# A change to a kernel

A Trainium2 kernel in raw Bass. Each change is traced through the code before it is run; then its result is given, and at the end why.

## The inputs

From the reference program:

~~~python
kernel_name = 'mk_adj_preln_d1_adj_r2_a637f5'
_drawn_inputs = setup_inputs
def setup_inputs(seed: int=0):
    np.random.seed(seed)
    _w = jnp.asarray
    def _rec_inputs():
        import jax
        import jax.numpy as jnp
        _gk = jax.random.key(seed)
        x = -0.0005207 + 1.001 * jax.random.normal(jax.random.fold_in(_gk, 1), (4096, 256), jnp.float32)
        _a = jax.random.bernoulli(jax.random.fold_in(_gk, 2), 0.00390625, (4096, 4096))
        _af = _a.astype(jnp.float32)
        adj = _af
        return (x, adj)
    x, adj = _rec_inputs()
    def _L0_gnn_setup():
        import jax, jax.numpy as jnp
        import numpy as np
        N = 2048
        INPUT_DIM = 256
        KEY_DIM = 64
        OUT_DIM = 256
        N_HEADS = 8
        IDENTITY_BIAS = 0.01
        MASK_VAL = 1e+16
        def _xavier(key, shape, gain=np.sqrt(2.0)):
            std = gain * np.sqrt(2.0 / (shape[-2] + shape[-1]))
            return jax.random.normal(key, shape, dtype=jnp.float32) * np.float32(std)
        key = jax.random.key(seed)
        kx, ka, kk, kq, kv, ko = jax.random.split(key, 6)
        node_matrix = jax.random.normal(kx, (N, INPUT_DIM), dtype=jnp.float32)
        adjacency_matrix = jax.random.bernoulli(ka, 0.01, (N, N)).astype(jnp.float32)
        Wks = _xavier(kk, (N_HEADS, INPUT_DIM, KEY_DIM))
        Wqs = _xavier(kq, (N_HEADS, INPUT_DIM, KEY_DIM))
        Wvs = _xavier(kv, (N_HEADS, INPUT_DIM, KEY_DIM))
        Wo = _xavier(ko, (N_HEADS, KEY_DIM, OUT_DIM))
        return {'node_matrix': node_matrix, 'adjacency_matrix': adjacency_matrix, 'Wks': Wks, 'Wqs': Wqs, 'Wvs': Wvs, 'Wo': Wo}
    _L0_gnn_all = _L0_gnn_setup()
    _L0_gnn_in = {k: v for k, v in _L0_gnn_all.items() if k in ('Wks', 'Wqs', 'Wvs', 'Wo')}
    del _L0_gnn_all
    return {'x': x, 'adj': adj, 'L0_gnn_Wks': _L0_gnn_in['Wks'], 'L0_gnn_Wqs': _L0_gnn_in['Wqs'], 'L0_gnn_Wvs': _L0_gnn_in['Wvs'], 'L0_gnn_Wo': _L0_gnn_in['Wo']}
def setup_inputs(seed=0):
    import zlib
    import numpy as np
    out = dict(_drawn_inputs(seed))
    spreads = {}
    factors = {}
    for name, (base, spread) in spreads.items():
        noise = np.random.default_rng([zlib.crc32(name.encode()), seed]).standard_normal(out[name].shape)
        drawn = base * np.exp(spread * noise) if base else spread * noise
        out[name] = jnp.asarray(drawn.astype(out[name].dtype))
    for name, factor in factors.items():
        out[name] = (out[name] * factor).astype(out[name].dtype)
    return out
~~~

## The kernel

This version passes the check below. Lines that stand in the diff are not repeated here, as marked.

~~~python
from contextlib import ExitStack
import concourse.bass as bass
from concourse import mybir
from concourse.alu_op_type import AluOpType as ALU
ACT = mybir.ActivationFunctionType
AX_X = mybir.AxisListType.X
F32 = mybir.dt.float32
F32R = mybir.dt.float32r
BF16 = mybir.dt.bfloat16
N, D, HEADS, KD = 4096, 256, 8, 64
P = 128
DC = D // P
GROUP = 4
GROUPS = HEADS // GROUP
QT = 2
QW = QT * P
PAIRS = N // QW
STEPS = PAIRS * GROUP
MT = N // P
SLOT = 1024
SPT = N // SLOT
SLOTS = QT * SPT
TS = MT // 2
# ... lines 24 to 29 stand in the diff
MASK_VAL = 1e16
LOWEST = -3.0e38
PLAN = [1, 2, 3, 4, 5, 6, 7, None]
QUERY_AT = 3
START = 1
def count(i, h, per, extra):
    return i * (GROUP * per) + (h * per + extra)
# ... lines 37 to 197 stand in the diff
                body(i, h, True, True)
        for h in range(GROUP):
            body(PAIRS - 1, h, h + 1 < GROUP, h + 2 < GROUP)
    with nc.Block() as block:
        @block.sync
        def _(sp):
            def load_hq(i):
                sp.dma_start(hq[:, :, :], hT[:, :, bass.ds(i * QW, QW)]).then_inc(hq_in, 16)
            def load_base(i):
                sp.dma_start(acc[:, :, :], base[bass.ds(i * QW, QW), :].rearrange("(a p) d -> p a d", p=P)).then_inc(base_in, 16)
# ... lines 208 to 214 stand in the diff
                sp.wait_ge(q_proj, count(i, 4, 1, 0))
                load_hq(i + 1)
                store(i)
                load_base(i + 1)
            store(PAIRS - 1)
# ... lines 220 to 245 stand in the diff
                pe.wait_ge(q_lo, count(i, h, 1, 0))
# ... lines 247 to 254 stand in the diff
                    pe.wait_ge(q_hi, count(i, h, 1, 1))
                    pe.wait_ge(q_lo, count(i, h, 1, 1))
                if not (first and j < 2):
                    pe.wait_ge(slot_masked, count(i, h, SLOTS, j - 1))
# ... lines 259 to 265 stand in the diff
                if s % 4 == 0:
                    pe.wait_ge(probs_ready, count(i, h, SLOTS, SPT + s // 4 + 1))
                pe.wait_ge(pt_dve if s % 2 else pt_act, count(i, h, TS // 2, s // 2 + START))
                for a in range(2):
                    for q in range(QT):
                        col = (2 * s + a) * P
                        last = nc.tensor.transpose(psT[s % 2][:, a * QW + q * P:a * QW + (q + 1) * P],
                                                   S[:, h % 2, q, col:col + P], ident[:, :])
                last.then_inc(transposed, 1)
            def values(i, h, s):
                pe.wait_ge(pt_dve if s % 2 else pt_act, count(i, h, TS // 2, s // 2 + 1 + START))
                if s == 0:
                    pe.wait_ge(o_ready, count(i, h, 1, START))
                for a in range(2):
                    last = nc.tensor.matmul(psO[a * KD:(a + 1) * KD, 0:QW], V[:, 2 * s + a, h * KD:(h + 1) * KD],
                                            PT[:, s % RING, a * QW:(a + 1) * QW], start=(s == 0), stop=(s == TS - 1))
                last.then_inc(pt_free, 1)
            def project(i, h, nxt2):
                pe.wait_ge(o_ready, count(i, h, 1, 1 + START))
                pe.wait_ge(head_added, count(i, h, 1, START))
                if nxt2:
                    pe.wait_ge(q_lo, count(i, h, 1, 3))
                for q in range(QT):
                    last = nc.tensor.matmul(psP[:, q * D:(q + 1) * D], O[:, q * P:(q + 1) * P], wo[:, h, :], start=True, stop=True)
                last.then_inc(projected, 1)
            def step(i, h, nxt, nxt2):
                i1, h1 = (i, h + 1) if h + 1 < GROUP else (i + 1, 0)
                i2, h2 = (i, h + 2) if h + 2 < GROUP else (i + 1, h + 2 - GROUP)
                for c, j in enumerate(PLAN):
                    if nxt and j is not None:
                        scores(i1, h1, j)
                    transposes(i, h, 2 * c)
                    if c:
                        values(i, h, 2 * c - 2)
# ... lines 300 to 325 stand in the diff
                part = S[:, h % 2, q, k * SLOT:(k + 1) * SLOT]
                nc.scalar.activation(part, part, ACT.Exp, bias=negm[:, h % 2, q:q + 1],
                                     accum_out=sums[:, h % 2, q, k:k + 1]).then_inc(probs_ready, 1)
            def step(i, h, nxt, nxt2):
                i1, h1 = (i, h + 1) if h + 1 < GROUP else (i + 1, 0)
                i2, h2 = (i, h + 2) if h + 2 < GROUP else (i + 1, h + 2 - GROUP)
                for c in range(TS // 2):
                    s = 2 * c
                    act.wait_ge(transposed, count(i, h, TS, s + 1))
                    act.wait_ge(pt_free, count(i, h, TS, s + 1))
                    nc.scalar.activation(PT[:, s % RING, :], psT[0][:, :], ACT.Copy).then_inc(pt_act, 1)
                    if c % 2 == 0 and c < 6:
# ... lines 338 to 344 stand in the diff
                    exps(i1, h1, 1, 0)
# ... lines 346 to 365 stand in the diff
                    dve.wait_ge(bias_ready, i * QT + (q + 1))
                wait_apart(dve, scores_ready, count(i, h, SLOTS, j + 1), dve_passed)
                part = S[:, h % 2, q, k * SLOT:(k + 1) * SLOT]
                nc.vector.tensor_tensor_reduce(out=part, in0=psS[j % 2][:, :], in1=B[:, q, k * SLOT:(k + 1) * SLOT],
                                               scale=SCALE, scalar=LOWEST, op0=ALU.add, op1=ALU.max,
                                               accum_out=mx[:, h % 2, q, k:k + 1]).then_inc(slot_masked, 1)
                if k == SPT - 1:
                    dve.wait_ge(slot_masked, count(i, h, SLOTS, j + 1))
                    own = S[:, h % 2, q, bass.ds(i * QW + q * P, P)]
                    nc.vector.tensor_tensor(own, own, diag[:, :], ALU.add)
                    nc.vector.tensor_reduce(negm[:, h % 2, q:q + 1], mx[:, h % 2, q, :], AX_X, ALU.max,
                                            negate=True).then_inc(row_ready, 1)
            def denominators(i, h):
                dve.wait_ge(probs_ready, count(i, h, SLOTS, SLOTS))
                nc.vector.tensor_reduce(den[:, :], sums[:, h % 2, :, :], AX_X, ALU.add).then_inc(summed, 1)
                dve.wait_ge(summed, count(i, h, 1, 1))
                nc.vector.reciprocal(rden[:, :], den[:, :]).then_inc(den_ready, 1)
            def add_head(i, h):
                dve.wait_ge(projected, count(i, h, 1, 1 + START))
                dve.wait_ge(den_ready, count(i, h, 1, 1))
                if h == 0:
                    dve.wait_ge(base_in, i * 16 + 16)
                else:
                    dve.wait_ge(head_added, count(i, h, 1, START))
                if h == GROUP - 1:
                    dve.wait_ge(stored, i * 16 + 16 * START)
                dst = res if h == GROUP - 1 else acc
                for q in range(QT):
                    last = nc.vector.scalar_tensor_tensor(out=dst[:, q, :], in0=psP[:, q * D:(q + 1) * D],
                                                          scalar=rden[:, q:q + 1], in1=acc[:, q, :],
                                                          op0=ALU.mult, op1=ALU.add)
                last.then_inc(head_added, 1)
            def step(i, h, nxt, nxt2):
                i1, h1 = (i, h + 1) if h + 1 < GROUP else (i + 1, 0)
                i2, h2 = (i, h + 2) if h + 2 < GROUP else (i + 1, h + 2 - GROUP)
                for c, j in enumerate(PLAN):
                    if nxt and j is not None:
                        mask(i1, h1, j)
                    s = 2 * c + 1
# ... lines 405 to 420 stand in the diff
            steps(dve, step)
def build(nc, x, adj, Wk, Wq, Wv, Wo, out):
    hT = nc.dram_tensor("hT_scratch", [P, DC, N], F32, kind="Internal").ap()
    partial = nc.dram_tensor("partial_scratch", [N, D], F32, kind="Internal").ap()
    with ExitStack() as ctx:
        def sb(name, shape, dt=F32):
            return ctx.enter_context(nc.sbuf_tensor(name, shape, dt))
        def sem(name):
            return ctx.enter_context(nc.semaphore(name))
        K2 = sb("K2", [P, GROUP, N], F32R)
        V = sb("V", [P, MT, GROUP * KD])
# ... lines 432 to 441 stand in the diff
        res = sb("res", [P, QT, D])
        ident = sb("ident", [P, P])
        notI = sb("notI", [P, P], BF16)
        diag = sb("diag", [P, P])
        mx = sb("mx", [P, 2, QT, SPT])
        negm = sb("negm", [P, 2, QT])
        sums = sb("sums", [P, 2, QT, SPT])
        den = sb("den", [P, QT])
        rden = sb("rden", [P, QT])
        stats = sb("stats", [P, 2, CH // P, 6])
        mv = sb("mv", [P, 2, CH // P, 2])
        rstd = sb("rstd", [P, 2, CH // P])
        half = sb("half", [P, CH // P])
        psS = [ctx.enter_context(nc.psum_tensor(f"psS{j}", [P, SLOT], F32)) for j in range(2)]
        psT = [ctx.enter_context(nc.psum_tensor(f"psT{j}", [P, BANK], F32)) for j in range(2)]
# ... lines 457 to 467 stand in the diff
            def _(pool):
                nc.gpsimd.memset(ident[:, :], 0.0).then_inc(ones_set, 1)
                nc.gpsimd.memset(notI[:, :], 1.0).then_inc(ones_set, 1)
                nc.gpsimd.memset(diag[:, :], 0.0).then_inc(ones_set, 1)
                pool.wait_ge(ones_set, 3)
                for m, fill in ((ident, 1.0), (notI, 0.0), (diag, IDENTITY_BIAS)):
# ... lines 474 to 485 stand in the diff
    from concourse.bass_utils import run_bass_kernel_spmd
    nc = bacc.Bacc("TRN2", target_bir_lowering=False, num_devices=1)
    arrays, args = {}, []
    for name, a in (("x", x), ("adj", adj), ("Wk", L0_gnn_Wks), ("Wq", L0_gnn_Wqs), ("Wv", L0_gnn_Wvs), ("Wo", L0_gnn_Wo)):
        a = np.ascontiguousarray(a)
        arrays[f"in_{name}"] = a
        args.append(nc.dram_tensor(f"in_{name}", a.shape, mybir.dt.from_np(a.dtype), kind="ExternalInput").ap())
    out = nc.dram_tensor("out", [N, D], F32, kind="ExternalOutput").ap()
    build(nc, *args, out)
    r = run_bass_kernel_spmd(nc, [arrays], core_ids=[0])
    return r.results[0]["out"]
~~~

## The check

Each version is built for the chip and then run in the instruction-level simulator with its race detector on. The run must end, and the outputs must be finite and agree with the reference within bounds. A version can fail by a data race, a semaphore race, a deadlock, NaN or inf, wrong values, a read of memory that it has not written, or a refusal by the build. The simulator fills memory that was never written with NaN and refuses most reads of bytes that still belong to an earlier tile.

## Change 1, to the kernel above

~~~diff
--- before.py
+++ after.py
@@ -24,6 +24,8 @@
 RING = 4
 BANK = 512
 CH = 512
+CR = CH // P
+NC = N // CH
 EPS = 1e-5
 SCALE = float(KD) ** -0.5
 IDENTITY_BIAS = 0.01
@@ -37,161 +39,38 @@
 def wait_apart(engine, sem, value, passed):
     engine.wait_ge(sem, value)
     engine.sem_inc(passed, 1)
-def blk_norm(nc, sem, x, hT, xb, stats, mv, rstd, half, hb, psT, ident):
-    NB = N // CH
-    R = CH // P
-    x_v = x.rearrange("(n r p) d -> n p r d", p=P, r=R)
-    x_in = [sem(f"x_in{b}") for b in range(2)]
-    h_out = [sem(f"h_out{b}") for b in range(2)]
-    consts, stat1, aggr, var_ready, rstd_ready = (sem(s) for s in ("n_consts", "n_stat1", "n_aggr", "n_var", "n_rstd"))
-    normed, x_transposed, h_ready, passed = sem("normed"), sem("x_transposed"), sem("h_ready"), sem("n_passed")
-    with nc.Block() as block:
-        @block.sync
-        def _(sp):
-            def load(n, b):
-                sp.dma_start(xb[b], x_v[bass.ds(n, 1), :, :, :].rearrange("a p r d -> p (a r) d")).then_inc(x_in[b], 16)
-            load(0, 0)
-            load(1, 1)
-            with sp.Fori(0, NB // 2 - 1) as i:
-                for b in range(2):
-                    sp.wait_ge(x_transposed, i * 2 + b + 1)
-                    load(i * 2 + (b + 2), b)
-        @block.gpsimd
-        def _(pool):
-            with pool.Fori(0, NB // 2) as i:
-                for b in range(2):
-                    pool.wait_ge(var_ready, i * 2 + (b + 1))
-                    nc.gpsimd.tensor_tensor(rstd[:, b, :], mv[:, b, :, 1], half[:, :], ALU.pow).then_inc(rstd_ready, 1)
-        @block.vector
-        def _(dve):
-            nc.vector.memset(half[:, :], -0.5).then_inc(consts, 1)
-            dve.wait_ge(consts, 1)
-            with dve.Fori(0, NB // 2) as i:
-                for b in range(2):
-                    dve.wait_ge(x_in[b], i * 16 + 16)
-                    for r in range(R):
-                        nc.vector.bn_stats(stats[:, b, r, :], xb[b][:, r, :]).then_inc(stat1, 1)
-                    for r in range(R):
-                        wait_apart(dve, stat1, i * (2 * R) + (b * R + r + 1), passed)
-                        nc.vector.bn_aggr(mv[:, b, r, :], stats[:, b, r, :]).then_inc(aggr, 1)
-                    dve.wait_ge(aggr, i * (2 * R) + (b * R + R))
-                    nc.vector.tensor_scalar(mv[:, b, :, 1], mv[:, b, :, 1], EPS, None, ALU.add).then_inc(var_ready, 1)
-                    dve.wait_ge(rstd_ready, i * 2 + (b + 1))
-                    for r in range(R):
-                        last = nc.vector.tensor_scalar(xb[b][:, r, :], xb[b][:, r, :], mv[:, b, r, 0:1],
-                                                       rstd[:, b, r:r + 1], ALU.subtract, ALU.mult)
-                    last.then_inc(normed, 1)
-        @block.tensor
-        def _(pe):
-            with pe.Fori(0, NB // 2) as i:
-                for b in range(2):
-                    pe.wait_ge(normed, i * 2 + (b + 1))
-                    pe.wait_ge(h_ready, i * 2 + (b + START))
-                    for c in range(DC):
-                        for r in range(R):
-                            last = nc.tensor.transpose(psT[c][:, r * P:(r + 1) * P], xb[b][:, r, c * P:(c + 1) * P],
-                                                       ident[:, :])
-                    last.then_inc(x_transposed, 1)
-        @block.scalar
-        def _(act):
-            def one(i, b):
-                act.wait_ge(x_transposed, i * 2 + (b + 1))
-                for c in range(DC):
-                    last = nc.scalar.activation(hb[b][:, c, :], psT[c][:, :], ACT.Relu)
-                last.then_inc(h_ready, 1)
-                act.wait_ge(h_ready, i * 2 + (b + 1 + START))
-                act.dma_start(hT[:, :, bass.ds((i * 2 + b) * CH, CH)], hb[b]).then_inc(h_out[b], 16)
-            act.sem_inc(h_ready, START)
-            one(0, 0)
-            one(0, 1)
-            with act.Fori(1, NB // 2) as i:
-                for b in range(2):
-                    act.wait_ge(h_out[b], i * 16)
-                    one(i, b)
-            for b in range(2):
-                act.wait_ge(h_out[b], 16 * (NB // 2))
-def blk_keys_values(nc, sem, g, hT, Wq, Wk, Wv, Wo, K2, V, hc, wk, wv, wq, wo, psK, psV):
-    NC = N // CH
+def blk_group(nc, sem, g, x, hT, adj, Wk, Wq, Wv, Wo, base, result, t):
+    (K2, V, S, B, PT, QH, QL, hq, wq, wo, O, acc, res, ident, notI, diag, mx, negm, sums, den, rden,
+     stats, mv, rstd, half, xb, hc, wk, wv, psS, psT, psO, psP) = t
+    norm = g == 0
     heads = slice(g * GROUP, (g + 1) * GROUP)
-    w_in = sem(f"w_in{g}")
+    x_v = x.rearrange("(n r p) d -> n p r d", p=P, r=CR)
+    psK = [[psS[pair][:, b * BANK:(b + 1) * BANK] for b in range(2)] for pair in range(GROUP // 2)]
+    psV = [psO, psP]
+    x_in = [sem(f"x_in{g}{b}") for b in range(2)]
     h_in = [sem(f"h_in{g}{b}") for b in range(2)]
-    k_proj, v_proj, k_hi, k_lo, v_act, v_dve = (sem(f"{s}{g}") for s in ("k_proj", "v_proj", "k_hi", "k_lo", "v_act", "v_dve"))
-    with nc.Block() as block:
-        @block.sync
-        def _(sp):
-            def load(n, b):
-                sp.dma_start(hc[b], hT[:, :, bass.ds(n * CH, CH)]).then_inc(h_in[b], 16)
-            load(0, 0)
-            load(1, 1)
-            with sp.Fori(0, NC // 2 - 1) as i:
-                for b in range(2):
-                    sp.wait_ge(v_proj, i * 4 + (2 * b + 2))
-                    load(i * 2 + (b + 2), b)
-        @block.scalar
-        def _(act):
-            for w, dst in ((Wk, wk), (Wq, wq)):
-                for c in range(DC):
-                    for copy in range(2):
-                        act.dma_start(dst[:, c, :, copy * KD:(copy + 1) * KD],
-                                      w[heads, c * P:(c + 1) * P, :].rearrange("h p k -> p h k")).then_inc(w_in, 16)
-            for c in range(DC):
-                act.dma_start(wv[:, c, :].rearrange("p (h k) -> p h k", k=KD),
-                              Wv[heads, c * P:(c + 1) * P, :].rearrange("h p k -> p h k")).then_inc(w_in, 16)
-            for copy in range(2):
-                act.dma_start(wo[copy * KD:(copy + 1) * KD, :, :], Wo[heads, :, :].rearrange("h k d -> k h d")).then_inc(w_in, 16)
-            act.sem_inc(v_act, START)
-            with act.Fori(0, NC // 2) as i:
-                for b in range(2):
-                    for h in range(GROUP):
-                        act.wait_ge(k_proj, i * (2 * GROUP) + (b * GROUP + h + 1))
-                        nc.scalar.activation(K2[:, h, bass.ds((i * 2 + b) * CH, CH)], psK[h], ACT.Copy).then_inc(k_hi, 1)
-                    act.wait_ge(v_proj, i * 4 + (2 * b + 1))
-                    nc.scalar.activation(V[:, bass.ds((i * 2 + b) * 4, 2), :], psV[0][:, :].rearrange("p (a n) -> p a n", a=2),
-                                         ACT.Copy).then_inc(v_act, 1)
-        @block.vector
-        def _(dve):
-            dve.sem_inc(k_lo, START)
-            dve.sem_inc(v_dve, START)
-            with dve.Fori(0, NC // 2) as i:
-                for b in range(2):
-                    for h in range(GROUP):
-                        dve.wait_ge(k_hi, i * (2 * GROUP) + (b * GROUP + h + 1))
-                        lo = K2[KD:2 * KD, h, bass.ds((i * 2 + b) * CH, CH)]
-                        hi = K2.bitcast(F32)[KD:2 * KD, h, bass.ds((i * 2 + b) * CH, CH)]
-                        nc.vector.tensor_tensor(lo, psK[h][KD:2 * KD, :], hi, ALU.subtract).then_inc(k_lo, 1)
-                    dve.wait_ge(v_proj, i * 4 + (2 * b + 2))
-                    nc.vector.tensor_copy(V[:, bass.ds((i * 2 + b) * 4 + 2, 2), :],
-                                          psV[1][:, :].rearrange("p (a n) -> p a n", a=2)).then_inc(v_dve, 1)
-        @block.tensor
-        def _(pe):
-            pe.wait_ge(w_in, 16 * (4 * DC + DC + 2))
-            with pe.Fori(0, NC // 2) as i:
-                for b in range(2):
-                    pe.wait_ge(h_in[b], i * 16 + 16)
-                    pe.wait_ge(k_lo, i * (2 * GROUP) + (b * GROUP + START))
-                    for h in range(GROUP):
-                        for c in range(DC):
-                            last = nc.tensor.matmul(psK[h], wk[:, c, h, :], hc[b][:, c, :], start=(c == 0), stop=(c == DC - 1))
-                        last.then_inc(k_proj, 1)
-                    for u, read in ((0, v_act), (1, v_dve)):
-                        pe.wait_ge(read, i * 2 + (b + START))
-                        for a in range(2):
-                            m = 2 * u + a
-                            for c in range(DC):
-                                last = nc.tensor.matmul(psV[u][:, a * 256:(a + 1) * 256], hc[b][:, c, m * P:(m + 1) * P],
-                                                        wv[:, c, :], start=(c == 0), stop=(c == DC - 1))
-                        last.then_inc(v_proj, 1)
-def blk_attention(nc, sem, g, hT, adj, base, result, K2, V, wq, wo, S, B, notI, diag, QH, QL, hq, PT, O, acc, res,
-                  mx, negm, sums, den, rden, psS, psT, psO, psP, ident):
+    h_out = [sem(f"h_out{g}{b}") for b in range(2)]
+    (w_in, wqo_in, half_set, stat1, aggr, var_ready, rstd_ready, normed, x_transposed, h_ready, k_proj, v_proj, k_hi, k_lo,
+     v_act, v_dve) = (sem(f"{s}{g}") for s in (
+         "w_in", "wqo_in", "half_set", "stat1", "aggr", "var_ready", "rstd_ready", "normed", "x_transposed", "h_ready",
+         "k_proj", "v_proj", "k_hi", "k_lo", "v_act", "v_dve"))
     hq_in, base_in, stored = sem(f"hq_in{g}"), sem(f"base_in{g}"), sem(f"stored{g}")
     dve_passed, pool_passed = sem(f"dve_passed{g}"), sem(f"pool_passed{g}")
     adj_in = [sem(f"adj_in{g}{k}") for k in range(SPT)]
-    (bias_conv, bias_ready, q_proj, q_hi, q_lo, scores_ready, slot_masked, max_reduced, row_ready, probs_ready,
+    (bias_conv, bias_ready, q_proj, q_hi, q_lo, scores_ready, slot_masked, row_ready, probs_ready,
      transposed, pt_act, pt_dve, pt_free, o_ready, projected, summed, den_ready, head_added) = (
         sem(f"{s}{g}") for s in (
-            "bias_conv", "bias_ready", "q_proj", "q_hi", "q_lo", "scores_ready", "slot_masked", "max_reduced", "row_ready",
+            "bias_conv", "bias_ready", "q_proj", "q_hi", "q_lo", "scores_ready", "slot_masked", "row_ready",
             "probs_ready", "transposed", "pt_act", "pt_dve", "pt_free", "o_ready", "projected", "summed", "den_ready",
             "head_added"))
+    def chunks(engine, body):
+        with engine.Fori(0, NC // 2 - 1) as i:
+            for b in range(2):
+                body(i, b, True)
+        body(NC // 2 - 1, 0, True)
+        body(NC // 2 - 1, 1, False)
+    def after(i, b):
+        return (i, 1) if b == 0 else (i + 1, 0)
     def steps(engine, body):
         with engine.Fori(0, PAIRS - 1) as i:
             for h in range(GROUP):
@@ -208,7 +87,29 @@
             def store(i):
                 sp.wait_ge(head_added, count(i, 3, 1, 1 + START))
                 sp.dma_start(result[bass.ds(i * QW, QW), :].rearrange("(a p) d -> p a d", p=P), res[:, :, :]).then_inc(stored, 16)
+            def load_x(i, b):
+                sp.dma_start(xb[b], x_v[bass.ds(i * 2 + b, 1), :, :, :].rearrange("a p r d -> p (a r) d")).then_inc(x_in[b], 16)
+            def load_h(i, b):
+                sp.dma_start(hc[b], hT[:, :, bass.ds((i * 2 + b) * CH, CH)]).then_inc(h_in[b], 16)
+            load = load_x if norm else load_h
+            load(0, 0)
+            load(0, 1)
+            for c in range(DC):
+                sp.dma_start(wq[:, c, :].rearrange("p (h k) -> p h k", k=KD),
+                             Wq[heads, c * P:(c + 1) * P, :].rearrange("h p k -> p h k")).then_inc(wqo_in, 16)
+            for copy in range(2):
+                sp.dma_start(wo[copy * KD:(copy + 1) * KD, :, :], Wo[heads, :, :].rearrange("h k d -> k h d")).then_inc(wqo_in, 16)
+            with sp.Fori(0, NC // 2 - 1) as i:
+                for b in range(2):
+                    if norm:
+                        sp.wait_ge(x_transposed, i * 2 + b + 1)
+                    else:
+                        sp.wait_ge(v_proj, i * 4 + (2 * b + 2 + START))
+                    load(i + 1, b)
             sp.sem_inc(stored, 16 * START)
+            if norm:
+                for b in range(2):
+                    sp.wait_ge(h_out[b], 16 * (NC // 2 + START))
             load_hq(0)
             load_base(0)
             with sp.Fori(0, PAIRS - 1) as i:
@@ -220,26 +121,65 @@
             sp.wait_ge(stored, 16 * (PAIRS + START))
         @block.gpsimd
         def _(pool):
-            def fill(i, first):
+            def load_adj(i, q, first):
+                for k in range(SPT):
+                    if not first:
+                        pool.wait_ge(slot_masked, count(i, 0, SLOTS, q * SPT + k + 1 - SLOTS))
+                    rows = adj[bass.ds(i * QW + q * P, P), k * SLOT:(k + 1) * SLOT]
+                    pool.dma_start(B[:, q, k * SLOT:(k + 1) * SLOT], rows).then_inc(adj_in[k], 16)
+            def convert(i, q):
+                for k in range(SPT):
+                    wait_apart(pool, adj_in[k], i * (16 * QT) + 16 * (q + 1), pool_passed)
+                    part = B[:, q, k * SLOT:(k + 1) * SLOT]
+                    last = nc.gpsimd.tensor_scalar(part, part, -1.0, MASK_VAL / SCALE, ALU.add, ALU.mult)
+                last.then_inc(bias_conv, 1)
+                pool.wait_ge(bias_conv, i * QT + q + 1)
+                own = B[:, q, bass.ds(i * QW + q * P, P)]
+                nc.gpsimd.tensor_tensor(own, own, notI[:, :], ALU.mult).then_inc(bias_ready, 1)
+            for q in range(QT):
+                load_adj(0, q, True)
+            if norm:
+                pool.wait_ge(half_set, 1)
+                with pool.Fori(0, NC // 2) as i:
+                    for b in range(2):
+                        pool.wait_ge(var_ready, i * 2 + (b + 1))
+                        nc.gpsimd.tensor_tensor(rstd[:, b, :], mv[:, b, :, 1], half[:, :], ALU.pow).then_inc(rstd_ready, 1)
+            for q in range(QT):
+                convert(0, q)
+            with pool.Fori(1, PAIRS) as i:
                 for q in range(QT):
-                    for k in range(SPT):
-                        if not first:
-                            pool.wait_ge(slot_masked, count(i, 0, SLOTS, 0) - (SLOTS - (q * SPT + k + 1)))
-                        rows = adj[bass.ds(i * QW + q * P, P), k * SLOT:(k + 1) * SLOT]
-                        pool.dma_start(B[:, q, k * SLOT:(k + 1) * SLOT], rows).then_inc(adj_in[k], 16)
-                    for k in range(SPT):
-                        wait_apart(pool, adj_in[k], i * (16 * QT) + 16 * (q + 1), pool_passed)
-                        part = B[:, q, k * SLOT:(k + 1) * SLOT]
-                        last = nc.gpsimd.tensor_scalar(part, part, -1.0, MASK_VAL / SCALE, ALU.add, ALU.mult)
-                    last.then_inc(bias_conv, 1)
-                    pool.wait_ge(bias_conv, i * QT + q + 1)
-                    own = B[:, q, bass.ds(i * QW + q * P, P)]
-                    nc.gpsimd.tensor_tensor(own, own, notI[:, :], ALU.mult).then_inc(bias_ready, 1)
-            fill(0, True)
-            with pool.Fori(1, PAIRS) as i:
-                fill(i, False)
+                    load_adj(i, q, False)
+                    convert(i, q)
         @block.tensor
         def _(pe):
+            def transpose_x(i, b):
+                pe.wait_ge(normed, i * 2 + (b + 1))
+                pe.wait_ge(h_ready, i * 2 + (b + START))
+                for c in range(DC):
+                    for r in range(CR):
+                        last = nc.tensor.transpose(psT[c][:, r * P:(r + 1) * P], xb[b][:, r, c * P:(c + 1) * P], ident[:, :])
+                last.then_inc(x_transposed, 1)
+            def keys_values(i, b, nxt):
+                if norm:
+                    pe.wait_ge(h_ready, i * 2 + (b + 1 + START))
+                else:
+                    pe.wait_ge(h_in[b], i * 16 + 16)
+                for pair in range(GROUP // 2):
+                    pe.wait_ge(k_lo, i * (2 * GROUP) + (b * GROUP + 2 * (pair + 1)))
+                    for c in range(DC):
+                        last = nc.tensor.matmul(psK[pair][b], wk[:, c, pair * P:(pair + 1) * P], hc[b][:, c, :],
+                                                start=(c == 0), stop=(c == DC - 1))
+                    last.then_inc(k_proj, 1)
+                if norm and nxt:
+                    transpose_x(*after(i, b))
+                for u, read in ((0, v_act), (1, v_dve)):
+                    pe.wait_ge(read, i * 2 + (b + START))
+                    for a in range(2):
+                        m = 2 * u + a
+                        for c in range(DC):
+                            last = nc.tensor.matmul(psV[u][:, a * 256:(a + 1) * 256], hc[b][:, c, m * P:(m + 1) * P],
+                                                    wv[:, c, :], start=(c == 0), stop=(c == DC - 1))
+                    last.then_inc(v_proj, 1)
             def query(i, h, wait_hq, first):
                 if wait_hq:
                     pe.wait_ge(hq_in, i * 16 + 16)
@@ -247,8 +187,9 @@
                 if not first:
                     pe.wait_ge(head_added, count(i, h, 1, START - 2))
                 for c in range(DC):
-                    last = nc.tensor.matmul(psP[:, 0:QW], wq[:, c, h, :], hq[:, c, :], start=(c == 0), stop=(c == DC - 1))
-                last.then_inc(q_proj, 1)
+                    last = nc.tensor.matmul(psP[:, 0:QW], wq[:, c, h * KD:(h + 2) * KD], hq[:, c, :],
+                                            start=(c == 0), stop=(c == DC - 1))
+                last.then_inc(q_proj, 2)
             def scores(i, h, j, first=False):
                 q, k = divmod(j, SPT)
                 if j == 0:
@@ -259,7 +200,7 @@
                 for part, hi in ((QH, True), (QL, False)):
                     for b in range(SLOT // BANK):
                         col = k * SLOT + b * BANK
-                        last = nc.tensor.matmul(psS[j % 2][:, b * BANK:(b + 1) * BANK], part[:, h % 2, q * P:(q + 1) * P],
+                        last = nc.tensor.matmul(psS[j % 2][:, b * BANK:(b + 1) * BANK], part[:, h, q * P:(q + 1) * P],
                                                 K2[:, h, col:col + BANK], start=hi, stop=not hi)
                 last.then_inc(scores_ready, 1)
             def transposes(i, h, s):
@@ -300,26 +241,56 @@
                     transposes(i, h, 2 * c + 1)
                     if c:
                         values(i, h, 2 * c - 1)
-                    if nxt2 and c == QUERY_AT:
+                    if nxt2 and h % 2 == 0 and c == QUERY_AT:
                         query(i2, h2, h2 == 0, False)
                 values(i, h, TS - 2)
                 values(i, h, TS - 1)
                 if nxt2:
                     scores(i2, h2, 0)
                 project(i, h, nxt2)
+            pe.sem_inc(v_proj, START)
+            pe.wait_ge(w_in, 16 * 2 * DC)
+            if norm:
+                transpose_x(0, 0)
+            chunks(pe, keys_values)
             pe.sem_inc(pt_free, RING)
             pe.sem_inc(projected, START)
+            pe.wait_ge(wqo_in, 16 * (DC + 2))
+            pe.wait_ge(k_lo, NC * GROUP + 2 * GROUP)
+            pe.wait_ge(v_act, NC + START)
+            pe.wait_ge(v_dve, NC + START)
             query(0, 0, True, True)
-            query(0, 1, False, True)
             for j in range(SLOTS):
                 scores(0, 0, j, True)
             scores(0, 1, 0)
             steps(pe, step)
         @block.scalar
         def _(act):
+            def relu(i, b):
+                act.wait_ge(x_transposed, i * 2 + (b + 1))
+                act.wait_ge(v_proj, i * 4 + (2 * b - 2 + START) if b or not isinstance(i, int) or i else START)
+                act.wait_ge(h_out[b], i * 16 + 16 * START)
+                for c in range(DC):
+                    last = nc.scalar.activation(hc[b][:, c, :], psT[c][:, :], ACT.Relu)
+                last.then_inc(h_ready, 1)
+                act.wait_ge(h_ready, i * 2 + (b + 1 + START))
+                act.dma_start(hT[:, :, bass.ds((i * 2 + b) * CH, CH)], hc[b]).then_inc(h_out[b], 16)
+            def keys_values(i, b, nxt):
+                for h in range(GROUP):
+                    if h == 2 and norm and nxt:
+                        relu(*after(i, b))
+                    act.wait_ge(k_proj, i * GROUP + (b * (GROUP // 2) + h // 2 + 1))
+                    rows = slice(h % 2 * KD, (h % 2 + 1) * KD)
+                    nc.scalar.activation(K2[0:KD, h, bass.ds((i * 2 + b) * CH, CH)], psK[h // 2][b][rows, :], ACT.Copy).then_inc(k_hi, 1)
+                act.wait_ge(v_proj, i * 4 + (2 * b + 1 + START))
+                nc.scalar.activation(V[:, bass.ds((i * 2 + b) * CR, 2), :], psV[0][:, :].rearrange("p (a n) -> p a n", a=2),
+                                     ACT.Copy).then_inc(v_act, 1)
             def query_hi(i, h):
-                act.wait_ge(q_proj, count(i, h, 1, 1))
-                nc.scalar.activation(QH[:, h % 2, :], psP[:, 0:QW], ACT.Copy).then_inc(q_hi, 1)
+                act.wait_ge(q_proj, count(i, h, 1, 2))
+                for e in range(2):
+                    for half_ in range(2):
+                        last = nc.scalar.activation(QH[half_ * KD:(half_ + 1) * KD, h + e, :], psP[e * KD:(e + 1) * KD, 0:QW], ACT.Copy)
+                last.then_inc(q_hi, 2)
             def exps(i, h, q, k):
                 if k == 0:
                     act.wait_ge(row_ready, count(i, h, QT, q + 1))
@@ -338,7 +309,7 @@
                         exps(i, h, 1, c // 2 + 1)
                     if nxt and c >= SPT:
                         exps(i1, h1, 0, c - SPT)
-                    if nxt2 and c == QUERY_AT:
+                    if nxt2 and h % 2 == 0 and c == QUERY_AT:
                         act.wait_ge(scores_ready, count(i, h, SLOTS, SLOTS))
                         query_hi(i2, h2)
                 if nxt:
@@ -346,20 +317,60 @@
                 act.wait_ge(pt_free, count(i, h, TS, TS + RING))
                 act.wait_ge(projected, count(i, h, 1, START))
                 nc.scalar.activation(O[:, :], psO[:, 0:QW], ACT.Copy).then_inc(o_ready, 1)
+            for w, dst in ((Wk, wk), (Wv, wv)):
+                for c in range(DC):
+                    act.dma_start(dst[:, c, :].rearrange("p (h k) -> p h k", k=KD),
+                                  w[heads, c * P:(c + 1) * P, :].rearrange("h p k -> p h k")).then_inc(w_in, 16)
+            act.sem_inc(v_act, START)
+            if norm:
+                act.sem_inc(h_ready, START)
+                for b in range(2):
+                    act.sem_inc(h_out[b], 16 * START)
+                relu(0, 0)
+            chunks(act, keys_values)
             act.sem_inc(pt_act, START)
             act.sem_inc(o_ready, START)
             query_hi(0, 0)
-            query_hi(0, 1)
             for k in range(SPT):
                 exps(0, 0, 0, k)
             exps(0, 0, 1, 0)
             steps(act, step)
         @block.vector
         def _(dve):
+            def normalise(i, b):
+                dve.wait_ge(x_in[b], i * 16 + 16)
+                for r in range(CR):
+                    nc.vector.bn_stats(stats[:, b, r, :], xb[b][:, r, :]).then_inc(stat1, 1)
+                wait_apart(dve, stat1, i * (2 * CR) + (b + 1) * CR, dve_passed)
+                for r in range(CR):
+                    nc.vector.bn_aggr(mv[:, b, r, :], stats[:, b, r, :]).then_inc(aggr, 1)
+                dve.wait_ge(aggr, i * (2 * CR) + (b + 1) * CR)
+                nc.vector.tensor_scalar(mv[:, b, :, 1], mv[:, b, :, 1], EPS, None, ALU.add).then_inc(var_ready, 1)
+                dve.wait_ge(rstd_ready, i * 2 + (b + 1))
+                for r in range(CR):
+                    last = nc.vector.tensor_scalar(xb[b][:, r, :], xb[b][:, r, :], mv[:, b, r, 0:1],
+                                                   rstd[:, b, r:r + 1], ALU.subtract, ALU.mult)
+                last.then_inc(normed, 1)
+            def keys_values(i, b, nxt):
+                if norm and nxt:
+                    normalise(*after(i, b))
+                for h in range(GROUP):
+                    dve.wait_ge(k_hi, i * (2 * GROUP) + (b * GROUP + h + 1))
+                    rows = slice(h % 2 * KD, (h % 2 + 1) * KD)
+                    cols = bass.ds((i * 2 + b) * CH, CH)
+                    nc.vector.tensor_tensor(K2[KD:2 * KD, h, cols], psK[h // 2][b][rows, :], K2.bitcast(F32)[0:KD, h, cols],
+                                            ALU.subtract).then_inc(k_lo, 1)
+                dve.wait_ge(v_proj, i * 4 + (2 * b + 2 + START))
+                nc.vector.tensor_copy(V[:, bass.ds((i * 2 + b) * CR + 2, 2), :],
+                                      psV[1][:, :].rearrange("p (a n) -> p a n", a=2)).then_inc(v_dve, 1)
             def query_lo(i, h):
-                dve.wait_ge(q_hi, count(i, h, 1, 1))
-                nc.vector.tensor_tensor(QL[:, h % 2, :], psP[:, 0:QW], QH.bitcast(F32)[:, h % 2, :],
-                                        ALU.subtract).then_inc(q_lo, 1)
+                dve.wait_ge(q_hi, count(i, h, 1, 2))
+                for e in range(2):
+                    for half_ in range(2):
+                        rows = slice(half_ * KD, (half_ + 1) * KD)
+                        last = nc.vector.tensor_tensor(QL[rows, h + e, :], psP[e * KD:(e + 1) * KD, 0:QW],
+                                                       QH.bitcast(F32)[rows, h + e, :], ALU.subtract)
+                last.then_inc(q_lo, 2)
             def mask(i, h, j):
                 q, k = divmod(j, SPT)
                 if h == 0 and k == 0:
@@ -405,16 +416,24 @@
                     dve.wait_ge(transposed, count(i, h, TS, s + 1))
                     dve.wait_ge(pt_free, count(i, h, TS, s + 1))
                     nc.vector.tensor_copy(PT[:, s % RING, :], psT[1][:, :]).then_inc(pt_dve, 1)
-                    if nxt2 and c == QUERY_AT:
+                    if nxt2 and h % 2 == 0 and c == QUERY_AT:
                         query_lo(i2, h2)
                 denominators(i, h)
                 if nxt2:
                     mask(i2, h2, 0)
                 add_head(i, h)
+            dve.sem_inc(k_lo, 2 * GROUP)
+            dve.sem_inc(v_dve, START)
+            if norm:
+                nc.vector.memset(half[:, :], -0.5).then_inc(half_set, 1)
+                normalise(0, 0)
+            chunks(dve, keys_values)
             dve.sem_inc(pt_dve, START)
             dve.sem_inc(head_added, START)
+            if norm:
+                for b in range(2):
+                    dve.wait_ge(h_out[b], 16 * (NC // 2 + START))
             query_lo(0, 0)
-            query_lo(0, 1)
             for j in range(SLOTS):
                 mask(0, 0, j)
             mask(0, 1, 0)
@@ -432,10 +451,10 @@
         S = sb("S", [P, 2, QT, N])
         B = sb("B", [P, QT, N], BF16)
         PT = sb("PT", [P, RING, 2 * QW])
-        QH = sb("QH", [P, 2, QW], F32R)
-        QL = sb("QL", [P, 2, QW], F32R)
+        QH = sb("QH", [P, GROUP, QW], F32R)
+        QL = sb("QL", [P, GROUP, QW], F32R)
         hq = sb("hq", [P, DC, QW])
-        wq = sb("wq", [P, DC, GROUP, 2 * KD])
+        wq = sb("wq", [P, DC, GROUP * KD])
         wo = sb("wo", [P, GROUP, D])
         O = sb("O", [P, QW])
         acc = sb("acc", [P, QT, D])
@@ -457,11 +476,9 @@
         psO = ctx.enter_context(nc.psum_tensor("psO", [P, BANK], F32))
         psP = ctx.enter_context(nc.psum_tensor("psP", [P, BANK], F32))
         xb = [S[:, 0, 0, b * 1024:(b + 1) * 1024].rearrange("p (r d) -> p r d", d=D) for b in range(2)]
-        hb = [S[:, 0, 1, b * 1024:(b + 1) * 1024].rearrange("p (c n) -> p c n", c=DC) for b in range(2)]
         hc = [S[:, 1, 0, b * 1024:(b + 1) * 1024].rearrange("p (c n) -> p c n", c=DC) for b in range(2)]
-        wk = S[:, 1, 1, 0:1024].rearrange("p (c h k) -> p c h k", c=DC, h=GROUP)
-        wv = S[:, 1, 1, 1024:1536].rearrange("p (c n) -> p c n", c=DC)
-        psK = [psS[h // 2][:, (h % 2) * BANK:(h % 2 + 1) * BANK] for h in range(GROUP)]
+        wk = S[:, 1, 1, 0:512].rearrange("p (c n) -> p c n", c=DC)
+        wv = S[:, 1, 1, 512:1024].rearrange("p (c n) -> p c n", c=DC)
         ones_set, consts = sem("ones_set"), sem("consts")
         with nc.Block() as block:
             @block.gpsimd
@@ -474,12 +491,11 @@
                     nc.gpsimd.affine_select(out=m[:, :], in_=m[:, :], compare_op=ALU.not_equal, fill=fill, base=0,
                                             pattern=[[-1, P]], channel_multiplier=1).then_inc(consts, 1)
                 pool.wait_ge(consts, 3)
-        blk_norm(nc, sem, x, hT, xb, stats, mv, rstd, half, hb, psT, ident)
+        tiles = (K2, V, S, B, PT, QH, QL, hq, wq, wo, O, acc, res, ident, notI, diag, mx, negm, sums, den, rden,
+                 stats, mv, rstd, half, xb, hc, wk, wv, psS, psT, psO, psP)
         for g in range(GROUPS):
-            blk_keys_values(nc, sem, g, hT, Wq, Wk, Wv, Wo, K2, V, hc, wk, wv, wq, wo, psK, psT)
-            blk_attention(nc, sem, g, hT, adj, x if g == 0 else partial, out if g == GROUPS - 1 else partial,
-                          K2, V, wq, wo, S, B, notI, diag, QH, QL, hq, PT, O, acc, res,
-                          mx, negm, sums, den, rden, psS, psT, psO, psP, ident)
+            blk_group(nc, sem, g, x, hT, adj, Wk, Wq, Wv, Wo, x if g == 0 else partial,
+                      out if g == GROUPS - 1 else partial, tiles)
 def kernel(x, adj, L0_gnn_Wks, L0_gnn_Wqs, L0_gnn_Wvs, L0_gnn_Wo):
     import concourse.bacc as bacc
     import numpy as np
~~~

### Trace

1. The hunks in order.
- Constants: adds `CR` = 4 and `NC` = 8.
- The three block builders merge into `blk_group`. `psK[pair][b]` is a bank of `psS`, `psV` is `psO`/`psP`, and `max_reduced` is dropped.
- SP: `load_x`/`load_h`, `wq`/`wo` loads on `wqo_in`, and `h_out` waits before `load_hq`.
- Pool: `fill` splits into `load_adj` and `convert`, with a normalisation loop between their first uses (`B`, `adj_in[k]`).
- PE: `transpose_x`, paired `keys_values`, and a two-head `query` with `q_proj` += 2. `scores` indexes `QH`/`QL` by `h`, and new start waits appear.
- ACT: `relu`, `keys_values`, paired `query_hi`, weight loads.
- DVE: `normalise`, `keys_values`, paired `query_lo`, `h_out` waits.
- Tiles: `QH`/`QL` go to four slots, `wq` and `wk` halve, `wv` moves within `S`, and `hb` is gone.

2. Space, per partition in bytes: K2 65536, V 32768, S 65536, B 16384, PT 8192, QH+QL 8192, hq 2048, wq 2048, wo 4096, O 1024, acc+res 4096, ident/notI/diag 1280, small statistics 464. The sum is 211664 against about 212,800, so it fits by about 1,100. `wk` takes S[:,1,1,0:512] and `wv` takes 512:1024, clear of `hc` in S[:,1,0] and `xb` in S[:,0,0].

3. K chunks, with n = 2i+b. PE waits `k_lo` >= 4n + 2(pair+1), and the seed is 8. Bank `psK[pair][b]` was last read in chunk n-2, where `k_lo` reaches 8 + 4(n-2) + 2(pair+1), the same number. For n=0 pair 0 the wait is 2, met by the seed. For n=7 pair 1 it is 32, which is chunk 5 finished. ACT waits `k_proj` >= 2n + h//2 + 1, with two increments per chunk. Do ACT and DVE collide in a bank? ACT on h=1 reads rows 64:128 while DVE on h=0 reads rows 0:64. The Trainium skill's PSUM page says that different quadrants of one bank may be accessed together, so the hardware rule holds.

4. Operands. `K2[KD:2*KD, h, cols]` takes one PSUM input and one SBUF input at partition 0. The hang in the Trainium skill concerns two SBUF inputs in different quadrants, and only one input here is in SBUF. The value remains K minus its rounded high half, so the split is preserved. `query_hi` copies each 64-row half to both halves of its slot, as `scores` needs.

5. V chunks. `v_proj` starts at 1. ACT waits 2n+2 and DVE waits 2n+3, matching PE's two increments. PE waits `v_act`/`v_dve` >= n+1, so chunk n-1 has been read out. At the end PE waits `k_lo` >= 40, `v_act` >= 9 and `v_dve` >= 9, which are the exact totals before `psS` and `psP` are reused.

6. `relu(n)` overwrites `hc[b]`. It waits `v_proj` >= 2n-1, and after chunk n-2 the value is 1 + 2(n-1) = 2n-1. For n=0 and n=1 it waits 1. The DMA out of `hc[b]` is covered by `h_out[b]` >= 16i+16, with seed 16. `h_ready` is n+2 after relu n. `transpose_x(n)` waits n+1 for psT, and `keys_values` waits n+2 for `hc`.

7. Normalisation. `stat1` reaches 4n+4, the value waited for. `aggr` has the same count. `rstd_ready` reaches n+1. Pool reads `half` after `half_set` >= 1. SP reloads `xb[b]` for n+2 after `x_transposed` >= n+1, so each `x_in[b]` has one DMA in flight. In group 1 the reload waits `v_proj` >= 2n+3, the whole of chunk n.

8. Could the chunks deadlock? For chunk n, PE needs relu n. ACT runs relu n inside chunk n-1 after pair 0, and it needs only `transpose_x(n)`, which PE issues right after its K matmuls of n-1, and `v_proj` from chunk n-2. DVE normalises n before the K work of n-1. No cycle forms. The last trips are `body(3,0,True)`, which prepares chunk 7, and `body(3,1,False)`, which prepares none.

9. Paired queries. Step (i,0) issues query(i,2), and step (i,2) issues query(i+1,0). `q_proj` is then 4i+4 and 4i+6, while `query_hi` waits 4i+4 and 4i+6. SP's `count(i, 4, 1, 0)` = 4i+4 means that query(i,2) has finished with `hq`. `project` waits `q_lo` >= 4i+h+3: 4i+3, 4i+4, 4i+5, 4i+6 against 4i+4, 4i+4, 4i+6, 4i+6. All are met after the pending readout of `psP`. Slots 2 and 3 are rewritten after `scores_ready` reaches head (i,0), later than their use in tile i-1.

10. Are scratch bytes reused too early? DVE's `mask(0, 1, 0)` writes over `hc[0]`, and the `h_out[b]` waits of 16*(4+1) stand before it. `load_hq` reads hT behind the same waits. `xb`, `wk` and `wv` are read by PE before any `scores_ready`.

11. Pool's adjacency loads. Before, each q went load, wait, convert, and only then the next load. Now `for q in range(QT): load_adj(0, q, True)` issues q=0 and q=1 back to back. With `first` true there is no wait. Both DMAs for slot k do `.then_inc(adj_in[k], 16)`, to different halves of `B`. Then `convert(0, 0)` waits `adj_in[k]` at i*32 + 16*(0+1) = 16, while up to 32 can arrive.

12. Is the q=0 DMA ordered before the q=1 DMA by something else? The four k loads lie between them in issue order, but both leave from the Pool queue with no completion wait. The Trainium skill's DMA page says that each of 16 engines posts its own +1, and that two in-flight DMAs sharing a semaphore can satisfy the wait for the first with early increments of the second. For example, 15 from q=0 and 1 from q=1 give 16 while one engine's share of B[:, 0, slot] has not landed. The normalisation loop in between waits only on `half_set` and `var_ready`, neither fed by these DMAs, and group 1 skips it. Nothing closes this.

13. Does the wait for q=1 share the fault? It asks 32, the full total, so it is sound. In later trips `load_adj(i, q, False)` is followed at once by `convert(i, q)`, leaving one DMA per semaphore in flight. The fault is confined to the first query pair of each group, on all four `adj_in` semaphores.

14. Weighing. The counts of the merged phases, the paired queries and the space close. The wait for 16 on `adj_in[k]` can be met by increments of either of two unordered DMAs, on every run of the program's first tile. The unsafe read of `B` by the conversion is its consequence, so a detector should meet the ambiguous wait first. The forecast is a semaphore race at `convert(0, 0)`. The remaining doubt is whether the simulator treats DMAs of one queue as ordered.

Verdict before the run: it fails with a semaphore race (chance of passing: 10 in 100).

### Result

The version failed with a semaphore race.

~~~text
SemaphoreRace: Pool (I-187) waits for semaphore $129 adj_in00 >= 16, which can be met by Pool (I-160) (incremented it to 16) and also by Pool (I-164) (incremented it to 32): on hardware the wait may pass after either.
~~~

## Trying a fix

Steps 11 and 12 found it: Pool's wait for adj_in00 >= 16 (I-187) in `convert(0, 0)` can be met by either load on slot 0, I-160 or I-164. The repair keeps both loads early and makes the first tile's conversions wait for all `QT` loads, on every slot and in both groups.

~~~diff
--- before.py
+++ after.py
@@ -128,7 +128,7 @@
                     rows = adj[bass.ds(i * QW + q * P, P), k * SLOT:(k + 1) * SLOT]
                     pool.dma_start(B[:, q, k * SLOT:(k + 1) * SLOT], rows).then_inc(adj_in[k], 16)
-            def convert(i, q):
+            def convert(i, q, loaded):
                 for k in range(SPT):
-                    wait_apart(pool, adj_in[k], i * (16 * QT) + 16 * (q + 1), pool_passed)
+                    wait_apart(pool, adj_in[k], i * (16 * QT) + 16 * loaded, pool_passed)
                     part = B[:, q, k * SLOT:(k + 1) * SLOT]
                     last = nc.gpsimd.tensor_scalar(part, part, -1.0, MASK_VAL / SCALE, ALU.add, ALU.mult)
@@ -146,9 +146,9 @@
                         nc.gpsimd.tensor_tensor(rstd[:, b, :], mv[:, b, :, 1], half[:, :], ALU.pow).then_inc(rstd_ready, 1)
             for q in range(QT):
-                convert(0, q)
+                convert(0, q, QT)
             with pool.Fori(1, PAIRS) as i:
                 for q in range(QT):
                     load_adj(i, q, False)
-                    convert(i, q)
+                    convert(i, q, q + 1)
         @block.tensor
         def _(pe):
~~~

The first tile now waits for 32 on each `adj_in[k]`, a total that needs both loads in full. The next increment is issued by Pool only after these waits. Later trips keep 32i+16 and 32i+32 with one load in flight. Both prologue loads come before either conversion, so no deadlock is added, and space is unchanged. The counts of the merged phases close on paper; the remaining risk is a second fault hidden behind this early stop. Chance of passing: 85 in 100.

The patched version passed the check.

The run confirms that the race is gone and that no second fault stops this version in the check; it was not run on a chip. The patch cures the fault with more order than needed: in the first tile, the q=0 conversion of a slot now also waits for that slot's q=1 load. That overlap is given up. The early loads stay, and the waits of later tiles keep their values.

## Why change 1 failed

The deciding rule is the one that step 12 took from the DMA page: one semaphore per in-flight slot, because early engine increments of a second DMA can fill the count of the first. A wait for the full total of all DMAs in flight is sound too.

Before the change, `fill` converted q=0 before it loaded q=1, so each semaphore had one DMA in flight. By that page a chip would be harmed too: the conversion could read parts of `B[:, 0, ...]` that had not landed (not run).

The trace in hindsight. Steps 11 and 12 decided it. Step 12 has a small miscount. It says "The four k loads lie between them in issue order", but between the q=0 and q=1 loads of one slot lie three other loads, and the second is the fourth after the first. The cause stands. Step 8 says that relu n "needs only" `transpose_x(n)` and `v_proj` from chunk n-2, but `relu` also waits for `h_out[b]`, as step 6 says. The DMA that it waits for was issued by the earlier `relu` on the same `b` and needs nothing later, so there is still no cycle. The recounts of space (211664 bytes), `k_lo`, `v_proj`, `q_proj` and `q_lo` hold. The result settles the doubt left in step 14: for this wait the checker does not take the increments of these two DMAs of the Pool queue as ordered. Step 13 gave the number that the patched version uses, since a wait for 32 is the full total.

To carry over. When a load-then-wait loop is split so that loads are issued ahead, count the DMAs in flight on each semaphore. A wait for one of them, below the total that they can post together, is not safe while they are unordered. Give each DMA in flight its own semaphore, raise the wait to the total, or issue the later DMA only after the wait for the earlier one.
